# A change to a kernel

A Trainium2 kernel in Tile for eight cores. Each change is traced through the code before it is run; then its result is given, and at the end why.

## The reference

~~~python
import numpy as np
import jax
import jax.numpy as jnp
def _softmax(x, axis=-1):
    return jax.nn.softmax(x, axis=axis)
def _gelu(x):
    return jax.nn.gelu(x, approximate=True)
def _silu(x):
    return jax.nn.silu(x)
def _sigmoid(x):
    return jax.nn.sigmoid(x)
def _layernorm(x, axis=-1, eps=1e-05):
    m = jnp.mean(x, axis=axis, keepdims=True)
    v = jnp.var(x, axis=axis, keepdims=True)
    return (x - m) / jnp.sqrt(v + eps)
def _scatter_add(tgt, idx, src, axis=0):
    return tgt.at[idx].add(src)
def _segment_sum(src, seg, n):
    return jax.ops.segment_sum(src, seg, n)
kernel_name = 'mk_rec_standalone_d1_rec_r8_078547'
def setup_float32(seed: int=0):
    np.random.seed(seed)
    _w = jnp.asarray
    def _rec_inputs():
        import jax
        import jax.numpy as jnp
        _rk = jax.random.key(0)
        r_inputs = -4.11716e-05 + 1 * jax.random.normal(jax.random.fold_in(_rk, 1), (2048, 64, 256), jnp.float32)
        return r_inputs
    r_inputs = _rec_inputs()
    def _L0_rec_setup():
        import jax, jax.numpy as jnp
        import numpy as np
        B, N, D = (1024, 64, 256)
        key = jax.random.key(0)
        inputs = jax.random.normal(key, (B, N, D), dtype=jnp.float32)
        return {'inputs': inputs}
    _L0_rec_all = _L0_rec_setup()
    _L0_rec_in = {k: v for k, v in _L0_rec_all.items() if k in ()}
    del _L0_rec_all
    return {'r_inputs': r_inputs}
def reference_float32(r_inputs):
    import jax
    import jax.numpy as jnp
    def _L0_rec_ref(inputs):
        import jax, jax.numpy as jnp
        import numpy as np
        B, N, D = (1024, 64, 256)
        Z = jnp.einsum('bnd,bmd->bnm', inputs, inputs)
        n = inputs.shape[1]
        li, lj = jnp.tril_indices(n, k=-1)
        return Z[:, li, lj]
    y = _L0_rec_ref(r_inputs)
    return y
_drawn_inputs = setup_float32
def setup_float32(seed=0):
    import zlib
    import numpy as np
    out = dict(_drawn_inputs(seed))
    spreads = {}
    factors = {}
    for name, (base, spread) in spreads.items():
        noise = np.random.default_rng([zlib.crc32(name.encode()), seed]).standard_normal(out[name].shape)
        drawn = base * np.exp(spread * noise) if base else spread * noise
        out[name] = jnp.asarray(drawn.astype(out[name].dtype))
    for name, factor in factors.items():
        out[name] = (out[name] * factor).astype(out[name].dtype)
    return out
def setup_inputs():
    return {k: jnp.asarray(v).astype(jnp.bfloat16) for k, v in setup_float32(0).items()}
def reference(**inputs):
    out = reference_float32(**{k: v.astype(jnp.float32) for k, v in inputs.items()})
    return jax.tree.map(lambda v: v.astype(jnp.bfloat16), out)
~~~

## The kernel

This version passes the check below.

~~~python
import numpy as np
from concourse import mybir
import concourse.bass as bass
from concourse.libnrt import PhysicalAddress, get_dma_mask_from_physical, logical_to_physical_core_id
from concourse.masks import make_identity
BF = mybir.dt.bfloat16
F32 = mybir.dt.float32
PE = mybir.EngineType.PE
N_BIG = 288
BLK = 32
NBLK = N_BIG // BLK
CHUNKS = [[0], [1, 2], [3, 4], [5, 6], [7, 8]]
NSEG = 504
HSEG = NSEG // 2
def input_shard_spec():
    return {}
def _segments():
    segs = [[] for _ in range(4)]
    for i in range(1, 64):
        o = i * (i - 1) // 2
        j = 0
        while j < i:
            hs = (o + j) // HSEG
            e = min(i, (hs + 1) * HSEG - o)
            segs[hs // 2].append((i, j, e, hs % 2, o + j - hs * HSEG))
            j = e
    return segs
def _phys(arm, rank):
    return logical_to_physical_core_id(arm.logical - arm.logical % 8 + rank, arm.node_id_4, trn_type="TRN2")
def kernel(tc, ins, outs):
    nc = tc.nc
    x, out = ins["r_inputs"], outs[0]
    segs = _segments()
    perm = [(n % 2) * 32 + n // 2 for n in range(64)]
    sel_np = np.zeros((128, 2, 64), np.float32)
    for c in range(2):
        for j in range(64):
            sel_np[c * 64 + perm[j], c, j] = 1.0
    sel_dram = nc.inline_tensor(sel_np.reshape(128, 128).astype(mybir.dt.np(BF)))
    pid = nc.sync.partition_id()
    others = pid != 0
    is0 = pid == 0
    base = ((7 - pid) % 7) * N_BIG
    with (
        tc.sbuf_pool(name="const", bufs=1) as cpool,
        tc.sbuf_pool(name="xin", bufs=1) as xpool,
        tc.sbuf_pool(name="xt", bufs=4) as xtpool,
        tc.sbuf_pool(name="zs", bufs=2) as zpool,
        tc.sbuf_pool(name="os", bufs=1) as opool,
        tc.psum_pool(name="pt", bufs=4) as ptpool,
        tc.psum_pool(name="pg", bufs=2) as pgpool,
        tc.psum_pool(name="po", bufs=1) as popool,
    ):
        ident = cpool.tile([128, 128], BF, name="ident")
        make_identity(nc, ident[:])
        sel = cpool.tile([128, 2, 64], BF, name="sel")
        nc.scalar.dma_start(out=sel[:].rearrange("p c j -> p (c j)"), in_=sel_dram[:])
        X = [xpool.tile([128, 8, 512], BF, name=f"X{k}") for k in range(NBLK)]
        land = [xpool.tile([128, 7, 2, NSEG], BF, name=f"land{k}") for k in range(len(CHUNKS))]
        for k in range(1, NBLK):
            nc.gpsimd.memset(X[k][:].bitcast(F32), 0.0)
        for k in range(NBLK):
            if k == 0:
                off = (7 - pid) * N_BIG
                src = x[bass.ds(off, BLK)]
                kw = {}
            else:
                src = x[bass.ds(base + k * BLK, BLK)]
                kw = dict(cond=others)
            nc.sync.dma_start(
                out=X[k][:],
                in_=src.rearrange("(q g) (r h) d -> (g r) q (h d)", g=4, h=2),
                **kw,
            )
        xt = {}
        zs = {}
        otiles = [opool.tile([128, 2, NSEG], BF, name=f"o{k}") for k in range(len(CHUNKS))]
        chunk_of = {b: (ci, bi) for ci, ch in enumerate(CHUNKS) for bi, b in enumerate(ch)}
        def transposes(grp):
            b, half = divmod(grp, 2)
            for qq in range(2):
                pt = ptpool.tile([128, 2, 2, 4, 2, 32], BF, name="pt")
                for q2 in range(2):
                    q = half * 4 + qq * 2 + q2
                    for h in range(2):
                        for k in range(2):
                            nc.tensor.transpose(
                                pt[:, q2, k, :, h, :],
                                X[b][:, q, h * 256 + k * 128 : h * 256 + k * 128 + 128],
                                ident[:],
                            )
                t = xtpool.tile([128, 2, 2, 4, 64], BF, name=f"xt{qq}")
                src = pt[:].rearrange("p a b c d e -> p (a b c d e)")
                dst = t[:].rearrange("p a b c d -> p (a b c d)")
                if grp % 2 == 1 and qq == 1:
                    nc.scalar.copy(dst, src)
                else:
                    nc.vector.tensor_copy(dst, src)
                xt[(grp, qq)] = t
        def gram(grp):
            b, half = divmod(grp, 2)
            ci, bi = chunk_of[b]
            pg = pgpool.tile([128, 8, 64], F32, name="pg")
            for qq in range(2):
                t = xt.pop((grp, qq))
                for q2 in range(2):
                    for gp in range(2):
                        slot = qq * 4 + q2 * 2 + gp
                        for k in range(2):
                            for c in range(2):
                                a = t[:, q2, k, gp * 2 + c, :]
                                nc.tensor.matmul(
                                    pg[64 * c : 64 * c + 64, slot, :], a, a,
                                    start=(k == 0), stop=(k == 1),
                                )
            if (ci,) not in zs:
                z = zpool.tile([128, 64, 32], BF, name="zs")
                zs[(ci,)] = z
                if len(CHUNKS[ci]) == 1:
                    nc.gpsimd.memset(z[:, :, 16:32], 0.0)
            z = zs[(ci,)]
            p0 = bi * 16 + half * 8
            nc.scalar.copy(z[:, :, p0 : p0 + 8], pg[:].rearrange("p s m -> p m s"))
        def outp(ci):
            z = zs.pop((ci,))
            po = popool.tile([128, 2, 2, 256], F32, name="po")
            n = max(len(s) for s in segs)
            for r in range(n):
                for cg in range(4):
                    if r < len(segs[cg]):
                        i, j0, j1, h, o = segs[cg][r]
                        nc.tensor.matmul(
                            po[32 * cg : 32 * cg + 32, h, :, o : o + j1 - j0],
                            z[:, perm[i], :],
                            sel[:, :, j0:j1],
                            start=True, stop=True,
                        )
            nc.scalar.copy(
                otiles[ci][:].rearrange("p c (h e) -> p h c e", h=2), po[:, :, :, 0:HSEG]
            )
        ngrp = 2 * NBLK
        done_after = {2 * ch[-1] + 1: ci for ci, ch in enumerate(CHUNKS)}
        with tc.manual_schedule(engines={PE}):
            transposes(0)
            pend = None
            for g in range(ngrp):
                if g + 1 < ngrp:
                    transposes(g + 1)
                gram(g)
                if pend is not None:
                    outp(pend)
                    pend = None
                if g in done_after:
                    pend = done_after[g]
            outp(pend)
        for cg in range(4):
            nc.sync.dma_start(
                out=out[2016:2048, cg * NSEG : (cg + 1) * NSEG].rearrange("(p c) e -> p c e", c=2),
                in_=otiles[0][32 * cg : 32 * cg + 16, :, :],
                cond=is0,
            )
        with tc.collective(
            replica_groups=[list(range(8))], sems=len(CHUNKS), shared_outs=[l[:] for l in land]
        ) as cc:
            for arm in tc.SwitchCoreId([mybir.EngineType.Pool]):
                rank = arm.logical % 8
                to = _phys(arm, 0)
                pa = PhysicalAddress.from_phys(to)
                if rank == 0:
                    cc.wait_entry_barrier(synchronizes=[])
                    n = sum(get_dma_mask_from_physical(_phys(arm, r), to).bit_count() for r in range(1, 8))
                    for ci in range(len(CHUNKS)):
                        cc.wait_inc(cc.sems[ci], n, acquire=[land[ci][:]])
                else:
                    mask = get_dma_mask_from_physical(_phys(arm, rank), to)
                    for ci in range(len(CHUNKS)):
                        cc.remote_dma(
                            land[ci][:, 7 - rank, :, :],
                            otiles[ci][:],
                            remote_sem=cc.sems[ci],
                            pid=pa.pnc,
                            routing_id=pa.rid,
                            dma_engine_mask=mask,
                        )
        big = out[0:2016, :].rearrange("(s b) e -> s b e", s=7)
        for ci, ch in enumerate(CHUNKS):
            np_ = 16 * len(ch)
            for cg in range(4):
                for c in range(2):
                    rows = big[:, ch[0] * BLK : ch[0] * BLK + 2 * np_, cg * NSEG : (cg + 1) * NSEG]
                    nc.sync.dma_start(
                        out=rows.rearrange("s (p c) e -> c p s e", c=2)[c],
                        in_=land[ci][32 * cg : 32 * cg + np_, :, c, :],
                        cond=is0,
                    )
~~~

## The check

Each version is built for the chip and then run in the instruction-level simulator with its race detector on. The run must end, and the outputs must be finite and agree with the reference within bounds. A version can fail by a data race, a semaphore race, a deadlock, NaN or inf, wrong values, a read of memory that it has not written, or a refusal by the build. The simulator fills memory that was never written with NaN and refuses most reads of bytes that still belong to an earlier tile. Tile gives a tile its slot at its first write; tiles of one tag take their slots in the order in which the code first writes them, while other ready work may be reordered; a deadlock over slots is found when the kernel is built. The race detector takes semaphore waits and drains, with what follows from them, as order. Queue order serves between TensorE's matmuls and transposes, except in the row-tile case below; on another engine it does not order a compute instruction's write after an earlier compute instruction's read, whatever the distance. It also counts as data races, when nothing orders them, two engines on one PSUM bank and 32-partition quadrant, reads included; two matmuls from different row tiles of one tiling mode into one bank and quadrant; and two Pool instructions in which different Q7 cores both read or both write the same 16 partitions, the cores being counted from each operand's start partition. A wait on an engine's compute instruction covers its earlier compute instructions. Most reads of SBUF or PSUM bytes last written under another tensor's name are refused, padding included.

## Change 1, to the kernel above

~~~diff
--- before.py
+++ after.py
@@ -1,15 +1,17 @@
 import numpy as np
 from concourse import mybir
 import concourse.bass as bass
+from concourse.kernels.custom_comms.operand import DstId, remote_transfer
 from concourse.libnrt import PhysicalAddress, get_dma_mask_from_physical, logical_to_physical_core_id
-from concourse.masks import make_identity
 BF = mybir.dt.bfloat16
 F32 = mybir.dt.float32
-PE = mybir.EngineType.PE
-N_BIG = 288
-BLK = 32
-NBLK = N_BIG // BLK
-CHUNKS = [[0], [1, 2], [3, 4], [5, 6], [7, 8]]
+SP = mybir.EngineType.SP
+POOL = mybir.EngineType.Pool
+NB = 9
+NU = 2 * NB
+OWN0 = 1960
+OWN_U = 6
+RING = 6
 NSEG = 504
 HSEG = NSEG // 2
 def input_shard_spec():
@@ -27,6 +29,10 @@
     return segs
 def _phys(arm, rank):
     return logical_to_physical_core_id(arm.logical - arm.logical % 8 + rank, arm.node_id_4, trn_type="TRN2")
+def _split(mask, n):
+    bits = [b for b in range(16) if mask >> b & 1]
+    per = len(bits) // n
+    return [sum(1 << b for b in bits[i * per : (i + 1) * per]) for i in range(n)]
 def kernel(tc, ins, outs):
     nc = tc.nc
     x, out = ins["r_inputs"], outs[0]
@@ -40,156 +46,148 @@
     pid = nc.sync.partition_id()
     others = pid != 0
     is0 = pid == 0
-    base = ((7 - pid) % 7) * N_BIG
+    z0 = (8 - pid) // 8
     with (
-        tc.sbuf_pool(name="const", bufs=1) as cpool,
-        tc.sbuf_pool(name="xin", bufs=1) as xpool,
-        tc.sbuf_pool(name="xt", bufs=4) as xtpool,
-        tc.sbuf_pool(name="zs", bufs=2) as zpool,
-        tc.sbuf_pool(name="os", bufs=1) as opool,
-        tc.psum_pool(name="pt", bufs=4) as ptpool,
-        tc.psum_pool(name="pg", bufs=2) as pgpool,
-        tc.psum_pool(name="po", bufs=1) as popool,
+        tc.sbuf_pool(name="sb", bufs=1) as sb,
+        tc.psum_pool(name="ps", bufs=1) as ps,
     ):
-        ident = cpool.tile([128, 128], BF, name="ident")
-        make_identity(nc, ident[:])
-        sel = cpool.tile([128, 2, 64], BF, name="sel")
+        sel = sb.tile([128, 2, 64], BF, name="sel")
+        X = [sb.tile([128, 4, 512], BF, name=f"X{k}") for k in range(RING)]
+        XT = [sb.tile([128, 4, 4, 2, 32, 2], BF, name=f"XT{k}") for k in range(2)]
+        zs = sb.tile([128, 64, 2, 2, 4], BF, name="zs")
+        ot = [sb.tile([128, 2, NSEG], BF, name=f"ot{k}") for k in range(NB)]
+        land = [sb.tile([112 if u < NU - 1 else 56, 2016], BF, name=f"land{u}") for u in range(NU)]
+        pg = ps.tile([128, 4, 8, 64], F32, name="pg")
+        po = ps.tile([128, 2, 2, 256], F32, name="po")
         nc.scalar.dma_start(out=sel[:].rearrange("p c j -> p (c j)"), in_=sel_dram[:])
-        X = [xpool.tile([128, 8, 512], BF, name=f"X{k}") for k in range(NBLK)]
-        land = [xpool.tile([128, 7, 2, NSEG], BF, name=f"land{k}") for k in range(len(CHUNKS))]
-        for k in range(1, NBLK):
-            nc.gpsimd.memset(X[k][:].bitcast(F32), 0.0)
-        for k in range(NBLK):
-            if k == 0:
-                off = (7 - pid) * N_BIG
-                src = x[bass.ds(off, BLK)]
-                kw = {}
-            else:
-                src = x[bass.ds(base + k * BLK, BLK)]
-                kw = dict(cond=others)
-            nc.sync.dma_start(
-                out=X[k][:],
-                in_=src.rearrange("(q g) (r h) d -> (g r) q (h d)", g=4, h=2),
-                **kw,
-            )
-        xt = {}
-        zs = {}
-        otiles = [opool.tile([128, 2, NSEG], BF, name=f"o{k}") for k in range(len(CHUNKS))]
-        chunk_of = {b: (ci, bi) for ci, ch in enumerate(CHUNKS) for bi, b in enumerate(ch)}
-        def transposes(grp):
-            b, half = divmod(grp, 2)
-            for qq in range(2):
-                pt = ptpool.tile([128, 2, 2, 4, 2, 32], BF, name="pt")
-                for q2 in range(2):
-                    q = half * 4 + qq * 2 + q2
-                    for h in range(2):
-                        for k in range(2):
-                            nc.tensor.transpose(
-                                pt[:, q2, k, :, h, :],
-                                X[b][:, q, h * 256 + k * 128 : h * 256 + k * 128 + 128],
-                                ident[:],
+        xl = [tc.alloc_semaphore(f"xl{j}") for j in range(RING)]
+        tsem, gsem, zsem, psem, osem = (tc.alloc_semaphore(n) for n in ("tsem", "gsem", "zsem", "psem", "osem"))
+        done = {(osem, k + 1): [ot[k]] for k in range(NB)}
+        done[(osem, NB)] = [ot[NB - 1], sel, zs, pg, po] + X + XT
+        for s, v in [(tsem, NU), (gsem, 3 * NB), (zsem, 3 * NB), (psem, NB)]:
+            done[(s, v)] = []
+        for j in range(RING):
+            done[(xl[j], 16 * (NU // RING))] = []
+        with tc.tile_critical(done=done):
+            for u in range(NU):
+                if u >= RING:
+                    nc.sync.wait_ge(tsem, (u - RING + 1) * others)
+                last = u == NU - 1
+                nb = 8 if last else 16
+                off = (7 - pid) * nb + u * 112
+                own = OWN0 + 16 * u if u < OWN_U - 1 else 2032
+                if u < OWN_U:
+                    off = off + z0 * (own - 7 * nb - u * 112)
+                    kw = {}
+                else:
+                    kw = dict(cond=others)
+                src = x[bass.ds(off, nb)]
+                dst = X[u % RING][:, 0:4:2, :] if last else X[u % RING][:]
+                nc.sync.dma_start(
+                    out=dst,
+                    in_=src.rearrange("(q g) (r h) d -> (g r) q (h d)", g=4, h=2),
+                    **kw,
+                ).then_inc(xl[u % RING], 16)
+            nc.vector.memset(po[:], 0.0)
+            for u in range(NU):
+                nc.vector.wait_ge(xl[u % RING], 16 * (u // RING + 1))
+                if u >= 2:
+                    k = (u - 2) // 2
+                    nc.vector.wait_ge(gsem, 3 * k + (1 if u % 2 == 0 else 3))
+                nc.vector.transpose(
+                    XT[u % 2][:].rearrange("p b q h r e -> p (q h) b (r e)").bitcast(F32),
+                    X[u % RING][:].rearrange("p q (h b e) -> p (q h) b e", h=2, b=4).bitcast(F32),
+                ).then_inc(tsem, 1)
+            def gram(half, s2, last):
+                t = XT[half]
+                for st in range(8):
+                    cb, par = divmod(st, 2)
+                    for c in range(2):
+                        for g in range(4):
+                            a = t[32 * g : 32 * g + 32, cb, 2 * c + s2, :, :, par].rearrange("p h r -> p (h r)")
+                            mm = nc.tensor.matmul(
+                                pg[64 * c : 64 * c + 64, g, 2 * half + s2, :], a, a,
+                                start=(st == 0), stop=(st == 7),
                             )
-                t = xtpool.tile([128, 2, 2, 4, 64], BF, name=f"xt{qq}")
-                src = pt[:].rearrange("p a b c d e -> p (a b c d e)")
-                dst = t[:].rearrange("p a b c d -> p (a b c d)")
-                if grp % 2 == 1 and qq == 1:
-                    nc.scalar.copy(dst, src)
-                else:
-                    nc.vector.tensor_copy(dst, src)
-                xt[(grp, qq)] = t
-        def gram(grp):
-            b, half = divmod(grp, 2)
-            ci, bi = chunk_of[b]
-            pg = pgpool.tile([128, 8, 64], F32, name="pg")
-            for qq in range(2):
-                t = xt.pop((grp, qq))
-                for q2 in range(2):
-                    for gp in range(2):
-                        slot = qq * 4 + q2 * 2 + gp
-                        for k in range(2):
-                            for c in range(2):
-                                a = t[:, q2, k, gp * 2 + c, :]
-                                nc.tensor.matmul(
-                                    pg[64 * c : 64 * c + 64, slot, :], a, a,
-                                    start=(k == 0), stop=(k == 1),
-                                )
-            if (ci,) not in zs:
-                z = zpool.tile([128, 64, 32], BF, name="zs")
-                zs[(ci,)] = z
-                if len(CHUNKS[ci]) == 1:
-                    nc.gpsimd.memset(z[:, :, 16:32], 0.0)
-            z = zs[(ci,)]
-            p0 = bi * 16 + half * 8
-            nc.scalar.copy(z[:, :, p0 : p0 + 8], pg[:].rearrange("p s m -> p m s"))
-        def outp(ci):
-            z = zs.pop((ci,))
-            po = popool.tile([128, 2, 2, 256], F32, name="po")
-            n = max(len(s) for s in segs)
-            for r in range(n):
-                for cg in range(4):
-                    if r < len(segs[cg]):
-                        i, j0, j1, h, o = segs[cg][r]
-                        nc.tensor.matmul(
-                            po[32 * cg : 32 * cg + 32, h, :, o : o + j1 - j0],
-                            z[:, perm[i], :],
-                            sel[:, :, j0:j1],
-                            start=True, stop=True,
-                        )
-            nc.scalar.copy(
-                otiles[ci][:].rearrange("p c (h e) -> p h c e", h=2), po[:, :, :, 0:HSEG]
-            )
-        ngrp = 2 * NBLK
-        done_after = {2 * ch[-1] + 1: ci for ci, ch in enumerate(CHUNKS)}
-        with tc.manual_schedule(engines={PE}):
-            transposes(0)
-            pend = None
-            for g in range(ngrp):
-                if g + 1 < ngrp:
-                    transposes(g + 1)
-                gram(g)
-                if pend is not None:
-                    outp(pend)
-                    pend = None
-                if g in done_after:
-                    pend = done_after[g]
-            outp(pend)
-        for cg in range(4):
-            nc.sync.dma_start(
-                out=out[2016:2048, cg * NSEG : (cg + 1) * NSEG].rearrange("(p c) e -> p c e", c=2),
-                in_=otiles[0][32 * cg : 32 * cg + 16, :, :],
-                cond=is0,
-            )
+                if last:
+                    mm.then_inc(gsem, 1)
+            with nc.tensor.Fori(0, NB) as i:
+                nc.tensor.wait_ge(tsem, i * 2 + 1)
+                gram(0, 0, False)
+                gram(0, 1, True)
+                nc.tensor.wait_ge(tsem, i * 2 + 2)
+                gram(1, 0, True)
+                gram(1, 1, True)
+                nc.tensor.wait_ge(zsem, i * 3 + 3)
+                nc.tensor.wait_ge(osem, i)
+                n = max(len(s) for s in segs)
+                for r in range(n):
+                    for cg in range(4):
+                        if r < len(segs[cg]):
+                            a, j0, j1, h, o = segs[cg][r]
+                            mm = nc.tensor.matmul(
+                                po[32 * cg : 32 * cg + 16, h, :, o : o + j1 - j0],
+                                zs[:, perm[a]].rearrange("p a b c -> p (a b c)"),
+                                sel[:, :, j0:j1],
+                                start=True, stop=True,
+                            )
+                mm.then_inc(psem, 1)
+            for k in range(NB):
+                for e, (h, sl) in enumerate([(0, slice(0, 2)), (1, slice(0, 1)), (1, slice(1, 2))]):
+                    nc.scalar.wait_ge(gsem, 3 * k + e + 1)
+                    nc.scalar.copy(
+                        zs[:, :, h, sl, :].rearrange("p m s g -> p g s m"),
+                        pg[:, :, 2 * h + sl.start : 2 * h + sl.stop, :],
+                    ).then_inc(zsem, 1)
+                nc.scalar.wait_ge(psem, k + 1)
+                nc.scalar.copy(
+                    ot[k][:].rearrange("p c (h e) -> p h c e", h=2), po[:, :, :, 0:HSEG]
+                ).then_inc(osem, 1)
         with tc.collective(
-            replica_groups=[list(range(8))], sems=len(CHUNKS), shared_outs=[l[:] for l in land]
+            replica_groups=[list(range(8))], sems=NU, shared_outs=[l[:] for l in land]
         ) as cc:
-            for arm in tc.SwitchCoreId([mybir.EngineType.Pool]):
+            for arm in tc.SwitchCoreId([POOL]):
                 rank = arm.logical % 8
                 to = _phys(arm, 0)
                 pa = PhysicalAddress.from_phys(to)
                 if rank == 0:
                     cc.wait_entry_barrier(synchronizes=[])
                     n = sum(get_dma_mask_from_physical(_phys(arm, r), to).bit_count() for r in range(1, 8))
-                    for ci in range(len(CHUNKS)):
-                        cc.wait_inc(cc.sems[ci], n, acquire=[land[ci][:]])
+                    for u in range(NU):
+                        cc.wait_inc(cc.sems[u], n, acquire=[land[u][:]])
                 else:
-                    mask = get_dma_mask_from_physical(_phys(arm, rank), to)
-                    for ci in range(len(CHUNKS)):
-                        cc.remote_dma(
-                            land[ci][:, 7 - rank, :, :],
-                            otiles[ci][:],
-                            remote_sem=cc.sems[ci],
-                            pid=pa.pnc,
-                            routing_id=pa.rid,
-                            dma_engine_mask=mask,
-                        )
-        big = out[0:2016, :].rearrange("(s b) e -> s b e", s=7)
-        for ci, ch in enumerate(CHUNKS):
-            np_ = 16 * len(ch)
-            for cg in range(4):
-                for c in range(2):
-                    rows = big[:, ch[0] * BLK : ch[0] * BLK + 2 * np_, cg * NSEG : (cg + 1) * NSEG]
-                    nc.sync.dma_start(
-                        out=rows.rearrange("s (p c) e -> c p s e", c=2)[c],
-                        in_=land[ci][32 * cg : 32 * cg + np_, :, c, :],
-                        cond=is0,
-                    )
+                    masks = _split(get_dma_mask_from_physical(_phys(arm, rank), to), 8)
+                    s = 7 - rank
+                    for u in range(NU):
+                        k, half = divmod(u, 2)
+                        w = 8 if u < NU - 1 else 4
+                        tr = []
+                        for cg in range(4):
+                            for c in range(2):
+                                p = 2 * w * s + w * c
+                                q = 32 * cg + 8 * half
+                                tr.append(
+                                    remote_transfer(
+                                        dst_ids=[DstId(rid=pa.rid, pnc=pa.pnc)],
+                                        dma_engine_mask=masks[cg * 2 + c],
+                                        remote_sem=cc.sems[u].sem,
+                                        src=ot[k][q : q + w, c, :],
+                                        dst=land[u][p : p + w, NSEG * cg : NSEG * (cg + 1)],
+                                    )
+                                )
+                        cc.remote_dma_fused(tr)
+        with tc.manual_schedule(engines={SP}):
+            for u in range(NU):
+                if u < OWN_U and u % 2 == 0:
+                    for half in range(2):
+                        uu = u + half
+                        for cg in range(4):
+                            q = 32 * cg + 8 * half
+                            cols = slice(cg * NSEG, (cg + 1) * NSEG)
+                            if uu < OWN_U - 1:
+                                rows = out[OWN0 + 16 * uu : OWN0 + 16 * uu + 16, cols].rearrange("(c j) e -> j c e", c=2)
+                                nc.sync.dma_start(out=rows, in_=ot[u // 2][q : q + 8, :, :], cond=is0)
+                            else:
+                                nc.sync.dma_start(out=out[2040:2048, cols], in_=ot[u // 2][q : q + 8, 1, :], cond=is0)
+                n = 112 if u < NU - 1 else 56
+                nc.sync.dma_start(out=out[112 * u : 112 * u + n, :], in_=land[u][:], cond=is0)
~~~

### Trace

1. Inventory, in diff order.
   - Imports and constants: adds `remote_transfer` and drops `make_identity`; `NB = 9`, `NU = 18`, `OWN0 = 1960`, `RING = 6`.
   - `_split`: cuts a DMA mask into 8 parts.
   - `z0` replaces `base` in the load offsets.
   - Tiles: six `X`, two `XT`, one `zs`, nine `ot`, eighteen `land`; PSUM `pg` and `po`, each once.
   - Hand semaphores `xl[0..5]`, `tsem`, `gsem`, `zsem`, `psem`, `osem` in one `tile_critical` with a `done` map.
   - SP loads, DVE 32×32 transposes, a PE `Fori` of 9 trips, ACT evacuations.
   - Fused remote DMAs, 18 collective semaphores, and new output DMAs.

2. Load offsets. For pid 0, `z0 = 8 // 8 = 1`, so `off` becomes `own`: 1960, 1976, 1992, 2008, 2024, then 2032. For pid 1 to 7, `z0 = 0`. Unit 0 of pid 7 starts at 0 and that of pid 1 at 96. The last unit, u = 17, starts at 1904 and has 7·8 = 56 rows, ending at 1960. Together with core 0's 88 rows this is 2048. Every load stays inside `x`.

3. Ring of X. Is a slot overwritten while DVE reads it? Load u = 6 waits for `tsem` ≥ 1, which is transpose 0; u = 17 waits for 12, which is transpose 11, the previous reader of X[5]. On core 0 the wait is 0, but `cond=others` stops the write. Each ring semaphore has one load in flight, since load u + 6 follows transpose u, which waited for the earlier 16. That a skipped load still counts its 16 is not visible in the printed lines, so nothing is rested on it. At u = 17, `0:4:2` leaves q = 1 and 3 holding unit 11's data: written, finite, and not exported.

4. Transpose layout. Viewed as fp32 pairs, XT[32g+p, b, q, h, r, e] holds X[32g+r, q, h, b, 2p+e]. The slice `t[32g:32g+32, cb, 2*c+s2, :, :, par]` has 32 contraction rows and 64 columns in order (h r), which is `perm` order for n = 2r + h. Eight steps of `cb` and `par` cover 4·32·2 = 256 elements. Batch 8c + 4·s2 + g lands at partitions 64c of `pg`, bank g. The indices agree.

5. XT reuse. Transpose u = 2 waits for `gsem` ≥ 1 (after both grams on XT[0]), u = 3 for 3, and u = 17 has k = 7 and waits for 24. Per trip `gsem` rises after gram(0,1), gram(1,0) and gram(1,1), 27 in all, as `3 * NB` says. XT is protected.

6. PSUM layout. `pg` is 4·8·64 fp32 = 8 KiB per partition, 4 banks, with one bank per g. `po` is 4 KiB, 2 banks, with one per h. That makes 6 of 8. Row tile 32g writes only bank g, so two row tiles never meet in a bank and quadrant. One gram completes its `st` loop before the next starts in the same bank, so no open accumulation group loses its bits to another `start`. The Trainium skill's PSUM page states that a first matmul clears bits over the whole bank and written quadrants, not data; finished slots keep their values.

7. `po`. The memset precedes all transposes on DVE; PE waits for `tsem` ≥ 1, which covers it. Partitions 32cg+16 to 32cg+31 keep the zero that ACT reads. PE waits for `osem` ≥ i before rewriting `po`, and ACT waits for `psem` ≥ k+1 before reading. Columns 0:252 are all written. Closed by `nc.tensor.wait_ge(osem, i)`.

8. `zs`. PE waits for `zsem` ≥ 3i+3 before reading. ACT's next write needs `gsem` ≥ 3(k+1)+1, raised by a PE matmul after trip k's reads, and a wait covers earlier PE work. This is ordered.

9. `pg` within one trip: does ACT read a bank that PE is still writing? In trip 0, PE runs gram(0,0) and gram(0,1), slots 0 and 1 of banks 0 to 3, and raises `gsem` to 1. ACT passes `nc.scalar.wait_ge(gsem, 3 * k + e + 1)` with value 1 and reads `pg[:, :, 0:2, :]`: all 128 partitions, all four banks. PE's next wait is `nc.tensor.wait_ge(tsem, i * 2 + 2)`, that is `tsem` ≥ 2. Then gram(1,0) writes slot 2 of those same banks 0 to 3, in all four quadrants.

10. Could `tsem` ≥ 2 imply that ACT's read is over? It comes from transpose u = 1, which waits only for `xl[1]` ≥ 16. In a middle trip, i = 4, `tsem` ≥ 10 comes from transpose 9, with k = 3, so it waits for `gsem` ≥ 12, a PE count from trip 3. In the last trip, transpose 17 waits for `gsem` ≥ 24. Neither contains `zsem`. PE's only `zsem` wait, `nc.tensor.wait_ge(zsem, i * 3 + 3)`, stands after gram(1,1). So it orders trip i+1 behind the reads, not gram(1,0) of the same trip.

11. The second copy repeats the pattern: `gsem` = 3k+2 releases ACT on slot 2 of all four banks while gram(1,1), with no wait before it at all, writes slot 3 there. The slots are disjoint, but a slot is 64 fp32 of a 512-word bank. The PSUM page says that a TensorE write and a ScalarE read on one bank and 32-partition quadrant collide even at disjoint columns, and advises guarding by bank and quadrant. The check counts this as a data race. Inside `tile_critical` the semaphores are the printed ones, so no added wait is seen.

12. Remaining places. `land` rows 16s + 8c + j match output row 112u + 16s + 8c + j; for the last unit w = 4 gives 56 rows. Core 0's exports cover 1960 to 2039, then only c = 1 of u = 5 for 2040 to 2047. `_split` into 8 needs at least 8 mask bits, whose number is not printed. SBUF growth is modest: `land` 18·4032 bytes, `ot` 9·2016, X 6·4096, and two XT.

13. Weighing. The layout, ring, XT, `zs` and `po` orders hold. The fault that follows from the printed lines is the ScalarE evacuation of `pg` unordered with gram(1,0) and gram(1,1) in the same banks, on every trip and every core. No deadlock precedes it, because ACT and PE each find their counts. The forecast is a data race through PSUM bank sharing; the main residual doubt is an unseen build rule for the new transfers or tile shapes.

Verdict before the run: it fails with a data race (chance of passing: 8 in 100).

### Result

The version failed with a data race.

~~~text
concourse.bass_interp.WorkerRaceCondition: Worker process crashed during simulation: 1 (exit code 1), 2 (exit code 1), 3 (exit code 1), 4 (exit code 1), 5 (exit code 1), 6 (exit code 1), 7 (exit code 1), 8 (exit code 1)
Worker 1 raised bass_rust.PsumBankConflict: PSUM bank conflict (core 0): Activation READ(pg_140) and the earlier PE WRITE(pg_140) both use PSUM bank 0, partitions 0-31, and nothing orders them: the earlier instruction is PE instruction #145 and engine Activation is only synchronized with PE instructions through #128. Two engines may not access one 2048-byte PSUM bank within the same 32-partition quadrant at the same time, reads included and whether or not their bytes overlap (here partitions 0-63 on PE and 0-127 on Activation): the bank is one single-ported RAM per partition and the hardware d [cut]
Prior Instruction I-409 :  PE Matmult out=[dt.float32@pg_140_set+128:[[2048, 64], [1, 64]]] in=[dt.bfloat16@XT1_111_set+512:[[2048, 32], [2, 64]], dt.bfloat16@XT1_111_set+512:[[2048, 32], [2, 64]]] start_tensor_calc=False stop_tensor_calc=False tile_size=(32, 64) tile_position=(0, 0)  layer=timed_kernel
Current Instruction I-600 : ACT TensorCopy wait:S[gsem]>=1 out=[dt.bfloat16@zs_112_set:[[1024, 128], [1, 4], [4, 2], [16, 64]]] in=[dt.float32@pg_140_set:[[2048, 128], [512, 4], [1, 128]]]  update:S[zsem]++1 layer=timed_kernel
Prior Instruction Traceback:
File "kernel.py", line 119, in kernel
gram(1, 0, True)
File "kernel.py", line 108, in gram
mm = nc.tensor.matmul(
~~~

## Trying a fix

Steps 9 and 11 found this. PE #145 is step st = 2 of gram(1,0), slot 2 at pg+128. Activation's read of slots 0 and 1, released by gsem 1, knows PE through #128. One repair is to hold gram(1,0) and gram(1,1) behind the first and second copies.

~~~diff
--- before.py
+++ after.py
@@ -117,5 +117,7 @@
                 gram(0, 1, True)
                 nc.tensor.wait_ge(tsem, i * 2 + 2)
+                nc.tensor.wait_ge(zsem, i * 3 + 1)
                 gram(1, 0, True)
+                nc.tensor.wait_ge(zsem, i * 3 + 2)
                 gram(1, 1, True)
                 nc.tensor.wait_ge(zsem, i * 3 + 3)
~~~

Each pg copy now ends before PE writes its banks again. The counts are reachable: copy 3i+1 needs only gram(0,1) and the previous trip's psem, and copy 3i+2 needs gram(1,0), so no cycle forms. The existing zsem wait holds the next trip. No space is added. The residual risk is a fault the crash hid, in the eight-way mask split, the fused transfers or core 0's skipped loads. Chance of passing: 80 in 100.

The patched version failed with a semaphore race.

~~~text
concourse.bass_interp.WorkerRaceCondition: Worker process crashed during simulation: 1 (exit code 1)
Worker 1 raised bass_rust.SemaphoreRace: SP (I-154) increments semaphore 101:xl0 from 16 to 32 and is not ordered after DVE (I-201)'s wait for it >= 16, which can be met by SP (I-145) (incremented it to 16) and also by this update: on hardware the wait may pass after either.
~~~

### A second try, on top of the first

The PSUM conflict is gone, and a fault it hid now shows. The message names SP's raise of xl0 from 16 to 32 (I-154), unordered after DVE's wait for 16 (I-201). xl0 takes loads 0, 6 and 12, so this is load 6, likely on core 0. There `nc.sync.wait_ge(tsem, (u - RING + 1) * others)` waits for 0, yet the load skipped by `cond=others` still adds its 16. It is ordered after neither transpose 0's wait nor load 0's increment. Step 3 left that count open. On the other cores tsem 1 follows transpose 0, which followed the wait. One repair is to order each load u + 6 after transpose u on core 0 too. Dropping the factor does so for all six semaphores; dropping the skipped increments would starve DVE.

~~~diff
--- before.py
+++ after.py
@@ -72,5 +72,5 @@
             for u in range(NU):
                 if u >= RING:
-                    nc.sync.wait_ge(tsem, (u - RING + 1) * others)
+                    nc.sync.wait_ge(tsem, u - RING + 1)
                 last = u == NU - 1
                 nb = 8 if last else 16
~~~

Core 0 now takes the same order as cores 1 to 7: load u waits for transpose u - 6, whose own wait on that ring semaphore came first. The largest count waited for is 12 of 18, and transpose u - 6 needs no later load, so no cycle forms. The skipped loads still leave X written by units 0 to 5. What remains is a fault in the collective or exports that the earlier stops hid. Chance of passing: 84 in 100.

The patched version passed the check.

The passing run confirms the two `zsem` waits and the unscaled `tsem` wait together; the patched version was not run on a chip. The run of the first patch had already stopped reporting the PSUM conflict. The patch cures both faults. It gives up the overlap of gram(1,0) and gram(1,1) with the first two ACT copies, and core 0's freedom to issue later loads early. One `xl` semaphore per load would also mend the second fault.

## Why change 1 failed

The rule that decides the first fault is in the message and in the Trainium skill's PSUM page: a bank × quadrant is guarded as a whole, even between disjoint bytes. In the kernel before the change, `pg` was a pool tile of one bank in two slots, and Tile synchronised each tile's matmuls with its copy. Inside `tile_critical` the printed waits are the whole order between engines.

The second fault has another rule. An increment that a wait does not count is safe when it is ordered after the wait, or after the increments that the wait counted. A skipped load still makes its increment, so `cond=others` removes the write but not this duty. Before the change each `X` tile was loaded once and Tile supplied the semaphores.

On a chip (not run) an overlap raises `PSUM_COLLISION`, with wrong data in the read.

The trace in hindsight. Steps 9 to 11 decided the first fault, and they hold.

Step 3 is false in "Each ring semaphore has one load in flight": on core 0 the wait is for 0, so the three loads of a semaphore (u, u+6, u+12) are issued without it. Step 3 saw that zero and asked only whether data was overwritten, leaving the count aside. The second run shows that the increment matters, and step 13 is therefore false in saying that the ring order holds.

Step 12 is false in "SBUF growth is modest": `land`, `ot`, `X` and `XT` take 72576 + 18144 + 24576 + 8192 = 123488 bytes per partition, while the old `X` and `land` alone took 73728 + 70560 = 144288.

The number of mask bits is still not printed. The patched version leaves `_split` and the fused transfers as they were, and the check accepted them.

To carry over. When pool tiles in PSUM become one multi-bank tile with hand-written semaphores, check for each evacuation that the matmul engine's next write to a bank and quadrant that the copy reads is ordered after that copy, even at other columns. When a wait is switched off on one core because its DMA is skipped there, check also that the DMA's semaphore increment needs no order.
